# A change to a kernel

A Trainium2 kernel in raw Bass. Each change is traced through the code before it is run; then its result is given, and at the end why.

## The inputs

From the reference program:

~~~python
kernel_name = 'mk_conv_preact_d2_conv_nchw64_25e247'
~~~

The reference program's inputs, by name, type and shape:

~~~text
x: float32 [16, 64, 112, 112]
L0_conv_conv_w: float32 [4, 64, 64, 3, 3]
L0_conv_att_w1: float32 [16, 64]
L0_conv_att_w2: float32 [4, 16]
L1_conv_w1: float32 [2, 4, 16, 16]
L1_conv_w2: float32 [2, 4, 16, 16]
L1_conv_b1: float32 [2, 4, 16]
L1_conv_b2: float32 [2, 4, 16]
~~~

## The kernel

This version passes the check below. Parts that the changes do not touch are left out, as marked.

~~~python
import concourse.bass as bass
from concourse import mybir
from contextlib import ExitStack
import numpy as np
B, C, H, W = 16, 64, 112, 112
NEXP = 4
HID = 16
HW = H * W
PC = 32
UNITS = C // PC
HALF = H // 2
GROUP_N = 2 * HW
# ... lines 13 to 16 left out
NS1 = PC // 2
# ... lines 18 to 22 left out
EG = 4
NE = PC // EG
CH = 8
NCH = HALF // CH
CK = CH * W
RG = 4
NR = PC // 2 // RG
RB = NB * 64
TLC = 8
NTL = PC // TLC
LW = 128
SPILL = LW - W
S5 = 5.0
EPS = 1e-5
def _constants():
    h0 = np.array([-0.0017578125, 0.0, 0.022265625, -0.046875, -0.0482421875, 0.296875, 0.55546875, 0.296875,
                   -0.0482421875, -0.046875, 0.022265625, 0.0, -0.0017578125])
    h1 = np.array([-7.06261e-05, 0.0, 0.0013419, -0.0018834, -0.0071568, 0.023856, 0.0556431, -0.0516881,
                   -0.2997576, 0.5594308, -0.2997576, -0.0516881, 0.0556431, 0.023856, -0.0071568, -0.0018834,
                   0.0013419, 0.0, -7.06261e-05]).astype(np.float32).astype(np.float64)
    g0 = h1 * np.where(np.arange(19) % 2 == 1, 1.0, -1.0)
    g1 = h0 * np.where(np.arange(13) % 2 == 0, -1.0, 1.0)
    def matrix(f):
        n, p = H, (len(f) - 1) // 2
        m = np.zeros((n, n))
        for o in range(n):
            for t, v in enumerate(f):
                k = o + t - p
                k = -1 - k if k < 0 else (2 * n - 1 - k if k >= n else k)
                m[k, o] += v
        return m
    H0, H1, G0, G1 = (matrix(f) for f in (h0, h1, g0, g1))
    P = H0 @ G0
    def split(m):
        hi = m.astype(np.float16)
        return hi, (m - hi.astype(np.float64)).astype(np.float16)
    par = np.concatenate([np.arange(0, H, 2), np.arange(1, H, 2)])
    c = {}
    h1h, h1l = split(S5 * H1)
    c["colf"] = np.concatenate([(S5 * H0).astype(np.float16), h1h, h1l], 1)
    c["rowf"] = np.concatenate([(S5 * H0).astype(np.float16)[:, par], h1h[:, par], h1l[:, par]], 1)
# ... lines 64 to 70 stand in the diff
    ihh = np.zeros((2, 64, 2, 2, H), np.float16)
    for q in (0, 1):
        ihh[0, :HALF, 0, q], ihh[0, :HALF, 1, q], ihh[1, :HALF, 0, q] = g0h[q::2], g0l[q::2], g1h[q::2]
    c["ihh"] = ihh.reshape(128, 4 * H)
    e, o = np.zeros(H), np.zeros(H)
    e[0::2], o[1::2] = 1, 1
# ... lines 77 to 90 stand in the diff
    c["m1s"] = np.concatenate([np.repeat(np.tile(m1[hp].reshape(2, 4), (PC, 1)), PC, 1) for hp in (0, 1)], 1)
    c["m1s"] = np.tile(c["m1s"], (2, 1)).astype(np.float32)
    m2 = np.zeros((2, 2, 2, 2))
    m2[0, 0], m2[0, 1] = [[s, s], [s, -s]], [[-s, s], [s, s]]
    m2[1, 0], m2[1, 1] = [[s, s], [-s, s]], [[-s, s], [-s, -s]]
    m2 = np.repeat(m2.reshape(4, 2, 1, 2), PC, 2).reshape(4, 4 * PC)
    c["m2s"] = np.repeat(m2, PC, 0).astype(np.float32)
    ch = np.arange(128) % C
    c["selg"] = ((ch[:, None] // 2 == ch[None] // 2) / 4.0).astype(np.float32)
    c["selc"] = ((ch[:, None] == ch[None]) / 2.0).astype(np.float32)
    c["diag"] = (ch[:, None] == np.arange(C)[None]).astype(np.float32)
    pg = (np.arange(UNITS)[None] * PC + (np.arange(128) % C // 2)[:, None]) // 2
    c["pick"] = (pg[:, :, None] == np.arange(C // 2)).astype(np.float32).reshape(128, UNITS * C // 2)
    p32 = np.arange(C)[:, None]
    gs = ((p32 % 4 == 0) & (p32 // 4 == np.arange(PC // 2)[None])).astype(np.float32)
    c["gsel"] = np.tile(gs, (1, UNITS))
    c["half"] = np.full((128, 1), -0.5, np.float32)
    return c, dict(mix=float(h0.sum() * h1.sum()), hh=float(h1.sum() ** 2), low=float((h0.sum() * g0.sum()) ** 2))
CONSTS, SUMS = _constants()
def dynconv_dtcwt_kernel(nc, A, out):
    fp32, fp16 = mybir.dt.float32, mybir.dt.float16
    ALU, ACT, AX = mybir.AluOpType, mybir.ActivationFunctionType, mybir.AxisListType
    ctx = ExitStack()
# ... lines 114 to 120 stand in the diff
        stat_loads = ("selg", "selc", "diag", "half", "aw1", "aw2")
# ... lines 122 to 136 stand in the diff
        TLw = sb("TL", [H, 2, PC * W + SPILL], fp16)
        TL = TLw[:, :, 0:PC * W].rearrange("p a (c w) -> p a c w", w=W)
        Y2w = sb("Y2", [128, 4 * PC * W + SPILL], fp16)
        Y2 = Y2w[:, 0:4 * PC * W].rearrange("p (a b c w) -> p a b c w", a=2, b=2, c=PC)
        x0 = Y2w[:].bitcast(fp32)[:, 0:HALF * W]
        Y1w = sb("Y1", [128, 2 * PC * W + SPILL], fp16)
        Y1 = Y1w[:, 0:2 * PC * W].rearrange("p (a c w) -> p a c w", a=2, c=PC)
        squares = Y1w[0:W, :].bitcast(fp32)
        sq = squares[:, 0:2 * ROWS * C].rearrange("p (s n) -> p s n", s=2)
        acc = squares[:, 2 * ROWS * C:3 * ROWS * C]
        Z = sb("Z", [128, 2, 2, JG, ZW], fp16)
        rt = sb("rt", [128, 2 * JG, NB, HALF], fp32)
        R = sb("R", [128, 2, 2, 2 * JG, RB], fp16)
# ... lines 150 to 155 stand in the diff
        w16 = sb("w16", [128, 2, TAPS], fp16)
        bst = sb("bst", [128, 2 * NCH, 6], fp32)
        sm = sb("sm", [128, 32], fp32)
        gst = sb("gst", [128, 2, C // 2], fp32)
        gcol = sb("gcol", [128, 8, UNITS], fp32)
        junk = sb("junk", [128, C // 2], fp32)
        crow = sb("crow", [128, C], fp32)
        scol = sb("scol", [128, UNITS], fp32)
        shift16 = sb("shift16", [128, 2, UNITS], fp16)
        b1s = sb("b1s", [128, 2, UNITS], fp32)
        m0d = sb("m0d", [C, C], fp32)
        gd = sb("gd", [C, 2, C // 2], fp32)
        hb = k["m2s"][0:HID, :]
        MEAN, EX2, GM, GE2, CM, VAR, RS, POOL, SD = (sm[:, i:i + 1] for i in range(9))
        LOG, MX, NMX, SUM, RSUM, EXPD, AW = (sm[:, 10:14], sm[:, 14:15], sm[:, 15:16], sm[:, 16:17], sm[:, 17:18],
# ... lines 171 to 177 stand in the diff
            rp_full rp_hi rp_lo tl_done i1_done i_hi i_lo f_done o_ready""".split()
        S = {n: ctx.enter_context(nc.semaphore(n)) for n in names}
        xc_in = [ctx.enter_context(nc.semaphore(f"xc_in{s}")) for s in range(2)]
        xs_in = [ctx.enter_context(nc.semaphore(f"xs_in{s}")) for s in range(2)]
        x0_in = [ctx.enter_context(nc.semaphore(f"x0_in{q}")) for q in range(NCH)]
        o_out = [ctx.enter_context(nc.semaphore(f"o_out{s}")) for s in range(2)]
        block = ctx.enter_context(nc.Block())
        def bands(slot, part):
            return R[:, slot, part, :, :].rearrange("p j (b n) -> p j b n", b=NB)[:, :, :, 0:HALF]
        xin = A["x"].rearrange("b c (f n) -> b f c n", f=2)
        outv = out.rearrange("b c h w -> b h c w")
        A_MOMENTS, A_VARIANCE, A_POOLED, A_HIDDEN, A_LOGITS, A_LINKS = 2, 6, 8, 9, 12, 21
        G_POW, G_SCALES, G_BIAS, G_ROWS, G_LINKS, N_SETUP = 9, 13, 15, 17, 19, 6
        S1_BANKS, I_BANKS, F_BANKS = (2, 3, 4, 6), (0, 2), (4, 5)
        NEXT_BANKS = (7, 6)
        Y_BANKS, Y_LAST = (4, 7), (5, 6)
        Z_BANKS, Z_SECOND = 0, 6
        XS_CHUNKS = (NCH - NCH // 2, NCH // 2)
        def next_steps(e):
# ... lines 197 to 202 left out
        def _(sp):
            def load_chunk(n, q):
                for f in range(2):
                    c0 = (q % NCH) * CK
                    sp.dma_start(xc[64 * f:64 * f + 64, q % 2, :],
                                 xin[bass.ds(n, 1), f, :, c0:c0 + CK].rearrange("a c n -> (a c) n"))\
                      .then_inc(xc_in[q % 2], 16)
            def measure_loads(n, nn):
                for q in range(NCH + 1):
                    if q >= 2:
                        sp.wait_ge(S["bst_done"], nn * 2 * NCH + 2 * (q - 1))
                    else:
                        sp.wait_ge(S["chunk_lo"], nn * NCH - 1 + q)
                    load_chunk(n, q)
            def stack_chunk(nn, q):
                sp.wait_ge(S["chunk_lo"], nn * NCH + q + 1)
                for part in range(2):
                    for f in range(2):
                        r0 = 1 + f * HALF + q * CH
                        sp.dma_start(xs[64 * part:64 * part + 64, r0:r0 + CH, :],
                                     xring[64 * f:64 * f + 64, q % 2, part, :, :]).then_inc(xs_in[q % 2], 16)
            def split_loads(n, nn):
                sp.wait_ge(S["bst_done"], (nn + 1) * 2 * NCH)
# ... lines 226 to 231 left out
            def store(n, u, p):
                def one(e, o, t):
                    sp.wait_ge(S["o_ready"], u * NE + e + 1)
                    sp.dma_start(outv[bass.ds(n, 1), :, bass.ds(e * EG + p * PC, EG), :].rearrange("a h c w -> (a h) c w"),
                                 O[:, o % 2, :, :]).then_inc(o_out[o % 2], 16)
                pairs(sp, 0, NE, one)
            for s in range(2):
                sp.sem_inc(o_out[s], 16)
            sp.dma_start(xc[:, 0, 0:512], A["m1raw"]).then_inc(S["weights_in"], 16)
            sp.dma_start(rt[:, :, :, :].rearrange("p a b c -> p (a b c)")[:, 0:256], A["m2raw"]).then_inc(S["weights_in"], 16)
            for name in first_loads:
                sp.dma_start(k[name][:], A[name]).then_inc(S["weights_in"], 16)
            for q in range(NCH):
                for f in range(2):
                    sp.dma_start(x0[64 * f:64 * f + 64, q * CK:(q + 1) * CK], xin[0, f, :, q * CK:(q + 1) * CK])\
                      .then_inc(x0_in[q], 16)
            for name in stat_loads:
                sp.dma_start(k[name][:], A[name]).then_inc(S["stats_in"], 16)
            for name in late_loads:
                sp.dma_start(k[name][:], A[name]).then_inc(S["consts_in"], 16)
# ... lines 252 to 257 stand in the diff
                store(b, b * UNITS, 0)
                split_loads(nxt, b + 1)
                store(b, b * UNITS + 1, 1)
            for s in range(2):
                sp.wait_ge(xs_in[s], (B + 1) * 64 * XS_CHUNKS[s])
                sp.wait_ge(o_out[s], (B * UNITS * (NE // 2) + 1) * 16)
        @block.tensor
        def _(pe):
# ... lines 266 to 272 stand in the diff
                mm(PS[:, 5, 2:3], k["selc"][:], sm[:, 0:1], start=True, stop=True).then_inc(S["groups"], 1)
            def attention_hidden(nn):
                pe.wait_ge(S["a_chain"], nn * A_LINKS + A_POOLED)
                pe.nop(nofuse=True)
                mm(PS[0:HID, 5, 4:5], k["aw1"][:], POOL[0:C, :], start=True, stop=True).then_inc(S["att1"], 1)
            def attention_logits(nn):
                pe.wait_ge(S["a_chain"], nn * A_LINKS + A_HIDDEN)
                mm(PS[:, 5, 8:8 + NEXP], hb, k["aw2"][:], start=True, stop=True).then_inc(S["logits"], 1)
            def channel_sums(kk, first=False, last=False):
                for part in range(2):
                    i = mm(PS[:, 0, :], ones16[0:W, :], x1[:, part, :, bass.ds(kk * ROWS, ROWS)],
                       start=first and part == 0, stop=last and part == 1, skip_group_check=True)
                return i
            def conv_bank(kk, slot):
                n, last = 0, 6 * (ROWS + 2) - 1
                for row in range(ROWS + 2):
                    lo, hi = max(row - 2, 0), min(row, ROWS - 1)
                    for dx in range(3):
                        w0 = (dx * 3 + lo - (row - 2)) * C
                        for part in range(2):
                            i = mm(PS[:, 6 + slot, lo * C:(hi + 1) * C], xsw[:, bass.ds((kk * ROWS + row) * WP + dx, LW)],
                                   w16[:, part, w0:w0 + (hi - lo + 1) * C], start=(n == 0), stop=(n == last),
                                   skip_group_check=True)
                            n += 1
                i.then_inc(S["conv_done"], 1)
            def column_step(u, p, s, bank, depth):
# ... lines 299 to 301 left out
                o = PS[:, bank, 0:448].rearrange("p (n c q) -> p n c q", c=2, q=2)
                for j in range(2):
                    ch = s * 2 + (p * PC + j)
                    mm(o[:, :, j, :], x1_channel(0, ch), k["colf"][:, 0:224], start=(j == 0), stop=False,
                       skip_group_check=True)
                    mm(o[:, 56:112, j, :], x1_channel(0, ch), k["colf"][:, 224:336], start=False, stop=False,
                       skip_group_check=True)
                    i = mm(o[:, :, j, :], x1_channel(1, ch), k["colf"][:, 0:224], start=False, stop=(j == 1),
                           skip_group_check=True)
                i.then_inc(S["s1_done"], 1)
            def row_step(u, g, used=None, banks=Z_BANKS, lo_wait=None):
                if used is not None:
                    pe.wait_ge(S["z_lo"], u * NG + used)
                f = k["rowf"]
                for part in range(2):
                    if part and lo_wait is not None:
                        pe.wait_ge(S["t_lo"], lo_wait)
                    for jp in range(JG):
                        low, high = (T[:, part, lh, bass.ds(g * (2 * JG) + 2 * jp, 2), :, :]
                                     .rearrange("p j c q -> p (j c q)") for lh in range(2))
                        o = PS[:, banks + jp, :]
                        mm(o[:, 0:112], low, f[:, 112:224], start=(part == 0), stop=False, skip_group_check=True)
                        if part == 0:
                            mm(o[:, 0:112], low, f[:, 224:336], start=False, stop=False, skip_group_check=True)
                        i = mm(o[:, 112:336], high, f[:, 0:224], start=False, stop=(part == 1), skip_group_check=True)
                        if part == 0:
                            mm(o[:, 224:336], high, f[:, 224:336], start=False, stop=False, skip_group_check=True)
                i.then_inc(S["s2_done"], 1)
            def mix1(u, p, g, slot, reuse):
# ... lines 331 to 333 left out
                for n, (dpart, wpart, hp) in enumerate((d, w, q) for d, w in HI_LO for q in range(2)):
                    if n == 4:
                        pe.wait_ge(S["z_lo"], u * NG + g + 1)
                    for jj in range(2):
                        r = slice(64 * jj, 64 * jj + 64)
                        mv = Z[r, slot, dpart, :, :].rearrange("p j (b q i) -> p j b q i", b=NB, q=2)[:, :, :, hp, :]
                        i = mm(PS[:, 2 + jj, 0:JG * RW], m1w[r, p, hp, wpart, :], mv, start=(n == 0), stop=(n == 5))
                i.then_inc(S["m1_done"], 1)
            def mix2(u, p, g, slot, reuse, banks=Y_BANKS):
# ... lines 343 to 346 left out
                def halves(dpart, wpart):
                    for jj in range(2 * JG):
                        o1 = PS[:, banks[1], 0:256].rearrange("p (c w) -> p c w", w=4 * JG)[:, :, 2 * jj:2 * jj + 2]
                        for hp in range(2):
                            mm(o1[64 * hp:64 * hp + 64], R[:, slot, dpart, jj, 0:64], m2w[:, p, wpart, 64 * hp:64 * hp + 64],
                               start=(jj == 0 and dpart + wpart == 0), stop=(jj == 2 * JG - 1 and dpart == 1),
                               skip_group_check=True)
                def full(dpart, wpart):
                    for jj in range(2 * JG):
                        o2 = PS[:, banks[0], :].rearrange("p (q w) -> p q w", w=4 * JG)[:, :, 2 * jj:2 * jj + 2]
                        i = mm(o2, R[:, slot, dpart, jj, 64:192], m2w[:, p, wpart, :],
                               start=(jj == 0 and dpart + wpart == 0), stop=(jj == 2 * JG - 1 and dpart == 1),
                               skip_group_check=True)
# ... lines 360 to 368 left out
            def rows_low(u, e):
                if e >= 2:
                    pe.wait_ge(S["i_hi"], u * NE + e - 1)
                    pe.wait_ge(S["i_lo"], u * NE + e - 1)
                for c in range(EG):
                    a, ch = 224 * (c % 2), e * EG + c
                    for n, (dpart, f) in enumerate(HI_LO):
                        mm(PS[:, I_BANKS[e % 2] + c // 2, a:a + 112], TLw[:, dpart, bass.ds(ch * W, LW)], RP[:, f, ch // 2, :],
                           start=(c % 2 == 0 and n == 0), stop=False, skip_group_check=True)
            def rows_high(u, e):
                for c in range(EG):
                    a, ch, bank = 224 * (c % 2), e * EG + c, I_BANKS[e % 2] + c // 2
                    lo, hi = PS[:, bank, a:a + 112], PS[:, bank, a + 112:a + 224]
                    for dpart in range(2):
                        mm(lo, Y1w[:, bass.ds((dpart * PC + ch) * W, LW)], k["ilh"][:], start=False, stop=False, skip_group_check=True)
                    n = 0
                    for hp in range(2):
                        for dpart, f in HI_LO:
                            n += 1
                            i = mm(hi, Y2w[:, bass.ds(((dpart * 2 + hp) * PC + ch) * W, LW)], k["ihh"][:, f * 224 + hp * 112:f * 224 + hp * 112 + 112],
                                   start=False, stop=(n == 6 and c % 2 == 1), skip_group_check=True)
                i.then_inc(S["i1_done"], 1)
            def cols_residual(u, p, e):
# ... lines 392 to 403 stand in the diff
                for c in range(EG):
                    for dpart, band, f in ((0, 0, 0), (0, 0, 112), (1, 0, 0), (0, 1, 224), (1, 1, 224)):
                        n0 = ((dpart * EG + c) * 2 + band) * H
                        i = mm(PS[:, F_BANKS[e % 2], 112 * c:112 * c + 112], Iw[:, e % 2, n0:n0 + LW],
                               k["icol"][:, f:f + 112], start=False,
                               stop=(band == 1 and dpart == 1 and c == EG - 1), skip_group_check=True)
                i.then_inc(S["f_done"], 1)
            def shift_sums(nn):
                pe.wait_ge(S["g_chain"], nn * G_LINKS + G_SCALES)
                for p in range(UNITS):
                    for n, (dpart, wpart, hp) in enumerate((d, w, q) for d, w in HI_LO for q in range(2)):
                        i = mm(PS[:, 5, 2 * C + p:2 * C + p + 1], m1w[0:64, p, hp, wpart, :], shift16[0:64, dpart, p:p + 1],
                               start=(n == 0), stop=(n == 5), skip_group_check=True)
                i.then_inc(S["shift_sums"], 1)
            def mixing(u, p, sums, early, between):
                if p == 0:
                    pe.wait_ge(S["t_hi"], (u + 1) * NS1)
                    row_step(u, 0, lo_wait=(u + 1) * NS1)
                row_step(u, 1, banks=Z_SECOND)
# ... lines 423 to 450 left out
            def inverse(u, p, small, small_read, next_image=None):
# ... lines 452 to 458 left out
                for e in range(NE - 1):
# ... lines 460 to 470 left out
                    if e == 0:
                        small_read()
                    cols_residual(u, p, e + 1)
                    if p == 1 and e == 0:
                        cols_bands(u, e)
                if p == 0:
                    pe.wait_ge(S["t_hi"], (u + 2) * NS1)
                    row_step(u + 1, 0, lo_wait=(u + 2) * NS1)
                else:
                    next_image()
                cols_bands(u, NE - 1)
            def chunk_in(n, q):
                pe.wait_ge(xs_in[q % 2], n * (64 * XS_CHUNKS[q % 2]) + 64 * (q // 2 + 1))
            def first_bank(n):
                pe.wait_ge(S["a_chain"], (n + 1) * A_LINKS)
                chunk_in(n, 0)
                chunk_in(n, 1)
                conv_bank(0, 0)
            group_moments(0)
# ... lines 490 to 496 stand in the diff
            with pe.Fori(0, B) as b:
                u0, u1 = b * UNITS, b * UNITS + 1
                chunk_in(b, 2)
                conv_bank(1, 1)
                for kk in (2, 3):
                    chunk_in(b, kk + 1)
                    if kk == 2:
                        pe.wait_ge(S["x1_lo"], b * NCONV + 1)
                    conv_bank(kk, kk % 2)
                    pe.wait_ge(S["x1_lo"], b * NCONV + kk)
                    channel_sums(kk - 2, first=(kk == 2))
                def conv(kk, o, t):
                    conv_bank(kk, o)
                    pe.wait_ge(S["x1_lo"], b * NCONV + kk)
                    channel_sums(kk - 2)
                chunk_in(b, NCH - 2)
                chunk_in(b, NCH - 1)
                pe.nop(nofuse=True)
                pairs(pe, 4, NCONV, conv)
                channel_sums(NCONV - 2)
                pe.wait_ge(S["m0_diag"], b + 1)
                mm(PS[:, 5, 0:C], ones32[0:C, :], m0d[:], start=True, stop=True)
# ... lines 519 to 523 left out
                for r in range(ROWS):
                    i = mm(PS[:, 1, 0:C], ones32[:], acc[:, r * C:(r + 1) * C], start=(r == 0), stop=(r == ROWS - 1))
# ... lines 526 to 528 left out
                def scale_row():
                    pe.wait_ge(S["g_chain"], b * G_LINKS + G_ROWS)
                    mm(PS[:, 5, C:2 * C], ones32[0:C, :], gd[:, :, :].rearrange("p a g -> p (a g)"), start=True,
# ... lines 532 to 540 left out
        def _(act):
            copy = nc.scalar.copy
            def conv(b, kk, slot, reuse, last=False):
                act.wait_ge(S["conv_done"], b * NCONV + kk + 1)
                hi = copy(x1[:, 0, :, bass.ds(kk * ROWS, ROWS)], PS[0:W, 6 + slot, :].rearrange("p (r c) -> p c r", r=ROWS))
# ... lines 546 to 551 left out
            def t_hi(u, s, bank):
                act.wait_ge(S["s1_done"], u * NS1 + s + 1)
                copy(T[:, 0, :, :, bass.ds(s * 2, 2), :].rearrange("p l v c q -> p (l v) (c q)"),
                     PS[0:H, bank, 0:448].rearrange("p (n m) -> p n m", m=4)).then_inc(S["t_hi"], 1)
# ... lines 556 to 561 left out
            def r_full(u, p, g, reuse=True):
# ... lines 563 to 565 left out
                for i, c0, c1 in ((0, 0, 2 * HALF), (1, 2 * HALF, NB * HALF)):
                    ins = nc.scalar.activation(rt[:, :, :, :].rearrange("p (j q) b i -> p q j (b i)", j=JG)[:, :, :, c0:c1],
                                               PS[:, 2:4, 0:JG * RW].rearrange("p q (j n) -> p q j n", j=JG)[:, :, :, c0:c1],
                                               ACT.Relu, bias=b1s[:, i, p:p + 1])
                ins.then_inc(S["r_full"], 1)
            def y_hi(u, g, banks=Y_BANKS):
                act.wait_ge(S["m2_done"], u * NG + g + 1)
                w = bass.ds(g * (4 * JG), 4 * JG)
                copy(Y2[:, 0, :, :, w], PS[:, banks[0], :].rearrange("p (q c w) -> p q c w", q=2, w=4 * JG))\
                    .then_inc(S["y2_hi"], 1)
                copy(Y1[:, 0, :, w], PS[:, banks[1], 0:256].rearrange("p (c w) -> p c w", w=4 * JG))\
                    .then_inc(S["y_hi"], 1)
            def rp_hi(u, r):
                act.wait_ge(S["rp_full"], u * NR + r + 1)
                copy(RP[:, 0, bass.ds(r * RG, RG), :].rearrange("p g h -> p (g h)"), lt[:].rearrange("p g h -> p (g h)"))\
                    .then_inc(S["rp_hi"], 1)
            def i_hi(u, e):
                act.wait_ge(S["i1_done"], u * NE + e + 1)
                if e >= 2:
                    act.wait_ge(S["f_done"], u * NE + e - 1)
                copy(I[:, e % 2, 0, :, :, :].rearrange("p (a c) l h -> p a (c l h)", a=2),
                     PS[0:W, I_BANKS[e % 2]:I_BANKS[e % 2] + 2, 0:448])\
                    .then_inc(S["i_hi"], 1)
            def ring_hi(nn, q, slot, source, stacked):
                act.wait_ge(S["chunk_norm"], nn * NCH + q + 1)
                if stacked is not None:
                    act.wait_ge(xs_in[slot], (nn * XS_CHUNKS[slot] + stacked) * 64)
                copy(xring[:, slot, 0, :, 1:1 + W], source.rearrange("p (r w) -> p r w", r=CH))\
                    .then_inc(S["chunk_hi"], 1)
# ... lines 595 to 615 left out
                pairs(act, 2, NG, step, unroll=4, skip=1)
                r_full(u, p, NG - 1)
                y_hi(u, NG - 2)
                y_hi(u, NG - 1, Y_LAST)
                if p == 0:
                    t_hi(u + 1, 0, NEXT_BANKS[0])
            def inverse(u, p, small):
                i_hi(u, 0)
                for e in range(NE - 1):
                    if p == 0:
                        for s in next_steps(e)[:2]:
                            t_hi(u + 1, s, NEXT_BANKS[s % 2])
                    i_hi(u, e + 1)
                    if p == 0:
                        for s in next_steps(e)[2:]:
                            t_hi(u + 1, s, NEXT_BANKS[s % 2])
                    if e == 0:
                        small()
            def expo(nn):
# ... lines 635 to 643 stand in the diff
                if q == 1:
                    expo(0)
            act.wait_ge(S["consts_in"], 16 * len(late_loads))
            with act.Fori(0, B) as b:
                conv(b, 0, 0, False)
                conv(b, 1, 1, False)
                pairs(act, 2, NCONV - 2, lambda kk, o, t: conv(b, kk, o, True))
                conv(b, NCONV - 2, 0, True)
                conv(b, NCONV - 1, 1, True, True)
                u0, u1 = b * UNITS, b * UNITS + 1
                for s in range(NS1):
                    t_hi(u0, s, S1_BANKS[s % 4])
                act.wait_ge(S["g_chain"], b * G_LINKS + G_SCALES)
                mixing(u0, 0, b + 1, lambda: act.wait_ge(S["g_chain"], b * G_LINKS + G_BIAS))
                inverse(u0, 0, lambda: None)
                mixing(u1, 1, b + 1, None)
                inverse(u1, 1, lambda: expo(b + 1))
        @block.vector
        def _(dve):
            v = nc.vector
            def tt(o, a, b_, op):
                return v.tensor_tensor(o, a, b_, op)
# ... lines 666 to 678 left out
            def measure(nn, g, slot, half, count):
                if half == 0:
                    dve.wait_ge(xc_in[slot], ((nn - 1) * NCH + count) * 32)
                v.bn_stats(bst[:, bass.ds(g, 1), :].rearrange("p a n -> p (a n)"),
                           xc[:, slot, half * (CK // 2):(half + 1) * (CK // 2)]).then_inc(S["bst_done"], 1)
            def normalise(nn, slot, count):
                dve.wait_ge(xc_in[slot], ((nn - 1) * NCH + count) * 32)
                v.tensor_scalar(xc[:, slot, :], xc[:, slot, :], GM, RS, ALU.subtract, ALU.mult)\
                    .then_inc(S["chunk_norm"], 1)
            def moments(nn, link):
                dve.wait_ge(S["bst_done"], (nn + 1) * 2 * NCH)
# ... lines 690 to 692 left out
            def variance(nn, link):
                dve.wait_ge(S["groups"], nn + 1)
                link(lambda: v.tensor_copy(sm[:, 2:5], PS[:, 5, 0:3]))
                link(lambda: v.scalar_tensor_tensor(TM, GM, GM, GE2, ALU.mult, ALU.subtract))
                link(lambda: v.tensor_scalar(TM, TM, -1.0, 0.0, ALU.mult, ALU.max))
                link(lambda: v.tensor_scalar_add(VAR, TM, EPS))
            def pooled(nn, link):
                dve.wait_ge(S["pow0"], nn + 1)
                link(lambda: tt(SD, VAR, RS, ALU.mult))
                link(lambda: v.tensor_scalar(POOL, CM, GM, RS, ALU.subtract, ALU.mult))
# ... lines 703 to 710 left out
            def kernel_steps(nn, link):
# ... lines 712 to 717 left out
                ops += [lambda: v.scalar_tensor_tensor(mid, k["diag"][:], SD, mid, ALU.mult, ALU.add),
                        lambda: v.tensor_copy(w16[:, 0, :], wc[:]),
                        lambda: tt(w16[:, 1, :], wc[:], w16[:, 0, :], ALU.subtract)]
# ... lines 721 to 723 left out
            def gn1_steps(b, link):
# ... lines 725 to 736 left out
                link(lambda: tt(VR, MU, MU, ALU.mult))
# ... lines 738 to 745 left out
                link(lambda: tt(VR, SQ, VR, ALU.subtract))
# ... lines 747 to 751 left out
                link(lambda: tt(SHIFT, MU, RSTD, ALU.mult))
                link(lambda: v.tensor_scalar_mul(scol[:], RSTD, 1.0 / (S5 * S5)))
                yield
                link(lambda: v.tensor_copy(shift16[:, 0, :], SHIFT))
                link(lambda: tt(shift16[:, 1, :], SHIFT, shift16[:, 0, :], ALU.subtract))
# ... lines 757 to 764 left out
            def gn1_columns(link):
                sel = k["gsel"][:].rearrange("p (u g) -> p u g", u=UNITS)
                for i in range(2):
                    link(lambda: tt(gd[:, i, :].rearrange("p (u g) -> p u g", u=UNITS), sel,
                                    gcol[0:C, 3 + i, :].unsqueeze(2).to_broadcast([C, UNITS, PC // 2]), ALU.mult))
# ... lines 770 to 776 left out
            def conv(b, kk, slot, last=False):
# ... lines 778 to 781 left out
                r = bass.ds(kk * ROWS, ROWS)
                tt(x1[:, 1, :, r], PS[0:W, 6 + slot, :].rearrange("p (r c) -> p c r", r=ROWS), x1[:, 0, :, r],
                   ALU.subtract).then_inc(S["x1_lo"], 1)
            def t_lo(u, s, bank):
                dve.wait_ge(S["t_hi"], u * NS1 + s + 1)
                hi, lo = (T[:, i, :, :, bass.ds(s * 2, 2), :].rearrange("p l v c q -> p (l v) (c q)") for i in range(2))
                tt(lo, PS[0:H, bank, 0:448].rearrange("p (n m) -> p n m", m=4), hi, ALU.subtract)\
                    .then_inc(S["t_lo"], 1)
            def z_lo(u, p, g, slot, banks=Z_BANKS):
                dve.wait_ge(S["z_hi"], u * NG + g + 1)
                v.scalar_tensor_tensor(Z[:, slot, 1, :, :], PS[:, banks:banks + JG, 0:ZW], scol[:, p:p + 1],
                                       Z[:, slot, 0, :, :], ALU.mult, ALU.subtract).then_inc(S["z_lo"], 1)
# ... lines 794 to 798 left out
            def y_lo(u, g, banks=Y_BANKS):
                dve.wait_ge(S["y2_hi"], u * NG + g + 1)
                w = bass.ds(g * (4 * JG), 4 * JG)
                hi, lo = (Y2[:, i, :, :, w] for i in range(2))
                tt(lo, PS[:, banks[0], :].rearrange("p (q c w) -> p q c w", q=2, w=4 * JG), hi, ALU.subtract)
                dve.wait_ge(S["y_hi"], u * NG + g + 1)
                hi, lo = (Y1[:, i, :, w] for i in range(2))
                tt(lo, PS[:, banks[1], 0:256].rearrange("p (c w) -> p c w", w=4 * JG), hi, ALU.subtract)\
                    .then_inc(S["y_lo"], 1)
            def rp_full(u, p, r, reuse=True):
                if reuse:
                    dve.wait_ge(S["rp_lo"], u * NR + r)
                g0 = r * RG + p * (PC // 2)
                tt(lt[:], k["lowf"][:].unsqueeze(1).to_broadcast([H, RG, H]),
                   gst[0:H, 0, bass.ds(g0, RG)].unsqueeze(2).to_broadcast([H, RG, H]), ALU.mult)\
                    .then_inc(S["rp_full"], 1)
            def i_lo(u, e):
                dve.wait_ge(S["i_hi"], u * NE + e + 1)
                hi, lo = (I[:, e % 2, i, :, :, :].rearrange("p (a c) l h -> p a (c l h)", a=2) for i in range(2))
                tt(lo, PS[0:W, I_BANKS[e % 2]:I_BANKS[e % 2] + 2, 0:448], hi, ALU.subtract).then_inc(S["i_lo"], 1)
            def output(u, p, e):
                dve.wait_ge(S["f_done"], u * NE + e + 1)
                dve.wait_ge(o_out[e % 2], (u * (NE // 2) + (e // 2 + 1)) * 16)
                c0 = p * PC + e * EG
                v.scalar_tensor_tensor(O[:, e % 2, :, :],
                                       PS[0:H, F_BANKS[e % 2], 0:EG * W].rearrange("p (c w) -> p c w", c=EG),
                                       1.0 / (S5 * S5), crow[0:H, c0:c0 + EG].unsqueeze(2).to_broadcast([H, EG, W]),
                                       ALU.mult, ALU.add).then_inc(S["o_ready"], 1)
            def mixing(u, p, nn, scales, between):
# ... lines 828 to 857 left out
                tt(bands(1, 1), rt[:, :, :, :], bands(1, 0), ALU.subtract).then_inc(S["r_lo"], 1)
                y_lo(u, NG - 2)
                y_lo(u, NG - 1, Y_LAST)
                if p == 0:
                    t_lo(u + 1, 0, NEXT_BANKS[0])
            def inverse(u, p, small):
                if p == 1:
                    small(-1)
                i_lo(u, 0)
                if p == 0:
                    small(-1)
                for e in range(NE - 1):
                    if p == 0:
                        for s in next_steps(e)[:2]:
                            t_lo(u + 1, s, NEXT_BANKS[s % 2])
                    i_lo(u, e + 1)
                    if p == 0:
                        for s in next_steps(e)[2:]:
                            t_lo(u + 1, s, NEXT_BANKS[s % 2])
                    output(u, p, e)
                    small(e)
                if p == 0:
# ... lines 880 to 885 stand in the diff
            def slink(ins):
                n_setup[0] += 1
                ins.then_inc(S["setup_chain"], 1)
                dve.wait_ge(S["setup_chain"], n_setup[0])
            dve.wait_ge(S["weights_in"], 16 * (len(first_loads) + 2))
            raw = xc[:, 0, 0:512].rearrange("p (u n) -> p u n", u=UNITS)
            raw2 = rt[:, :, :, :].rearrange("p a b c -> p (a b c)")[:, 0:256].rearrange("p (u n) -> p u n", u=UNITS)
            tt(bias, k["b2u"][:].unsqueeze(1).to_broadcast([64, C // EG, H]),
               k["b2"][:].unsqueeze(2).to_broadcast([64, C // EG, H]), ALU.mult).then_inc(S["bias_image"], 1)
            for r, signs, w in ((raw, "m1s", [m1w[:, :, :, i, :].rearrange("p u q n -> p (u q) n") for i in range(2)]),
                                (raw2, "m2s", [m2w[:, :, i, :] for i in range(2)])):
                n = k[signs].shape[1]
                slink(tt(r, r, k[signs][:].unsqueeze(1).to_broadcast([128, UNITS, n]), ALU.mult))
                r = r.rearrange("p u (q n) -> p (u q) n", n=128)
                slink(v.tensor_copy(w[0], r))
                slink(tt(w[1], r, w[0], ALU.subtract))
            assert n_setup[0] == N_SETUP
# ... lines 903 to 909 stand in the diff
                    part = x0[:, q * CK:(q + 1) * CK]
                    v.tensor_scalar(part, part, GM, RS, ALU.subtract, ALU.mult).then_inc(S["chunk_norm"], 1)
                hidden(0, link)
                logits(0, link)
                dve.wait_ge(S["consts_in"], 16 * len(late_loads))
                for _ in kernel_steps(0, link):
                    pass
                link.last()
            for g in range(2 * NCH):
                if g % 2 == 0:
                    dve.wait_ge(x0_in[g // 2], 32)
                v.bn_stats(bst[:, g, :], x0[:, g * (CK // 2):(g + 1) * (CK // 2)]).then_inc(S["bst_done"], 1)
            dve.wait_ge(S["stats_in"], 16 * len(stat_loads))
            setup_attention(chain("a_chain", A_LINKS, 0))
            with dve.Fori(0, B) as b:
                u0, u1, nn = b * UNITS, b * UNITS + 1, b + 1
                v.tensor_scalar(m0d[:], k["diag"][0:C, :], GM[0:C, :], None, ALU.mult).then_inc(S["m0_diag"], 1)
                pairs(dve, 0, NCONV - 2, lambda kk, o, t: conv(b, kk, o))
                conv(b, NCONV - 2, 0)
# ... lines 929 to 937 left out
                def rows():
# ... lines 939 to 944 left out
                mixing(u0, 0, nn, (columns, rows), lambda: None)
# ... lines 946 to 967 left out
        def _(pool):
# ... lines 969 to 981 left out
            def r_lo(u, g, slot):
                pool.wait_ge(S["r_hi"], u * NG + g + 1)
                v.tensor_tensor(bands(slot, 1), rt[:, :, :, :], bands(slot, 0), ALU.subtract).then_inc(S["r_lo"], 1)
            def ring_lo(nn, q, slot, source):
                pool.wait_ge(S["chunk_hi"], nn * NCH + q + 1)
                v.tensor_tensor(xring[:, slot, 1, :, 1:1 + W], source.rearrange("p (r w) -> p r w", r=CH),
                                xring[:, slot, 0, :, 1:1 + W], ALU.subtract).then_inc(S["chunk_lo"], 1)
            def rp_lo(u, r):
                pool.wait_ge(S["rp_hi"], u * NR + r + 1)
                o = bass.ds(r * RG, RG)
                v.tensor_tensor(RP[:, 1, o, :].rearrange("p g h -> p (g h)"), lt[:].rearrange("p g h -> p (g h)"),
                                RP[:, 0, o, :].rearrange("p g h -> p (g h)"), ALU.subtract).then_inc(S["rp_lo"], 1)
            def low_copy(u, n):
# ... lines 995 to 997 left out
                for part in range(2):
                    ins = v.tensor_copy(TL[:, part, cs, :].rearrange("p c (v q) -> p c v q", q=2),
                                        T[:, part, 0, :, cs, :].rearrange("p v c q -> p c v q"))
                ins.then_inc(S["tl_done"], 1)
            def next_low(u):
                for n in range(NTL):
                    pool.wait_ge(S["i1_done"], u * NE + (n + 1) * (TLC // EG))
                    low_copy(u + 1, n)
            def mixing(u, p, nn):
                r_lo(u, 0, 0)
                def step(g, o, t, first=False):
                    r_lo(u, g - 1, (o + 1) % 2)
                    if first:
                        rp_lo(u, 0)
                        if p == 1:
                            ring_lo(nn, 0, 0, xc[:, 1, :])
                    if o == 2:
                        rp_lo(u, t + 1)
                    if p == 1 and o % 2 == 1:
                        e = o // 2
                        ring_lo(nn, t * 2 + 1 + e, 1 - e, xc[:, e, :])
                for o in range(4):
                    step(2 + o, o, 0, o == 0)
                    if p == 0:
                        low_copy(u, o)
                pairs(pool, 2, NG, step, unroll=4, skip=1)
            v.memset(xs[:, 0, :], 0.0)
            v.memset(xsw[:, (H + 1) * WP:], 0.0)
            v.memset(x1w[:, 2 * C * H:], 0.0)
            v.memset(TLw[:, :, PC * W:], 0.0)
            v.memset(Y2w[:, 4 * PC * W:], 0.0)
            v.memset(Y1w[:, 2 * PC * W:], 0.0)
            v.memset(Iw[:, :, 4 * EG * H:], 0.0)
            for col in (0, W + 1):
                for slot in range(2):
                    ins = v.memset(xring[:, slot, :, :, col].rearrange("p a r -> p (a r)"), 0.0)
            ins.then_inc(S["pads"], 1)
            v.memset(R[:, 0, :, :, :].rearrange("p b c d -> p (b c d)"), 0.0)
            v.memset(R[:, 1, :, :, :].rearrange("p b c d -> p (b c d)"), 0.0).then_inc(S["pads"], 1)
            power("pow0", "a_chain", A_VARIANCE, RS, VAR, k["half"][:])
            for q in range(NCH):
                ring_lo(0, q, q % 2, x0[:, q * CK:(q + 1) * CK])
            with pool.Fori(0, B) as b:
                conv(b, 0, 0, True)
                conv(b, 1, 1)
                pairs(pool, 2, NCONV, lambda kk, o, t: conv(b, kk, o))
                power("pow1", "g_chain", b * G_LINKS + G_POW, gcol[:, 3, :], gcol[:, 2, :],
                      k["half"][:].to_broadcast([128, UNITS]))
                for p in range(UNITS):
                    u = b * UNITS + p
                    mixing(u, p, b + 1)
                    if p == 0:
                        power("pow0", "a_chain", (b + 1) * A_LINKS + A_VARIANCE, RS, VAR, k["half"][:])
                        next_low(u)
def _layout(a):
# ... lines 1053 to 1055 left out
    d["x"] = np.ascontiguousarray(x).reshape(B, C, HW)
    t = cw.transpose(2, 0, 4, 3, 1)[:, :, :, ::-1, :].reshape(C, NEXP * TAPS)
    d["cw"] = np.concatenate([t, t], 0)
    d["aw1"], d["aw2"] = a["L0_conv_att_w1"].T, a["L0_conv_att_w2"].T
    m1 = np.zeros((2, PC, 2, UNITS, 2, 2, 2, PC), np.float32)
    m2 = np.zeros((2, 2, PC, UNITS, 2, PC, 2), np.float32)
    bs = w1.shape[2]
    for u in range(UNITS):
        for q in range(PC // bs):
            s, blk = slice(q * bs, q * bs + bs), u * (PC // bs) + q
# ... lines 1066 to 1070 left out
    d["m1raw"], d["m2raw"] = m1.reshape(128, UNITS * 256), m2.reshape(128, UNITS * 128)
    d["b1"] = np.stack([np.tile(b1.reshape(2, C)[:, u * PC:(u + 1) * PC].reshape(-1), 2) for u in range(UNITS)], 1)
    bb = b2.reshape(2, C // EG, EG)
    d["b2"] = np.stack([bb[q % 2, :, cc] for _ in range(4) for cc in range(EG) for q in range(4)], 0)
    return {n: np.ascontiguousarray(v) for n, v in d.items()}
def kernel(**inputs):
# ... lines 1077 to 1082 left out
    out = nc.dram_tensor("out", (B, C, H, W), mybir.dt.float32, kind="ExternalOutput").ap()
# ... lines 1084 to 1086 left out
~~~

## The check

Each version is built for the chip and then run in the instruction-level simulator with its race detector on. The run must end, and the outputs must be finite and agree with the reference within bounds. A version can fail by a data race, a semaphore race, a deadlock, NaN or inf, wrong values, a read of memory that it has not written, or a refusal by the build. The simulator fills memory that was never written with NaN and refuses most reads of bytes that still belong to an earlier tile.

## Change 1, to the kernel above

~~~diff
--- before.py
+++ after.py
@@ -64,7 +64,7 @@
     c["lowf"] = P.astype(np.float32)
     g0h, g0l = split(S5 * G0)
     g1h = (S5 * G1).astype(np.float16)
-    c["icol"] = np.concatenate([g0h, g0l, g1h, (S5 * S5 * np.eye(H)).astype(np.float16)], 1)
+    c["icol"] = np.concatenate([g0h, g0l, g1h], 1)
     flh = np.zeros((128, H), np.float16)
     flh[:HALF], flh[64:64 + HALF] = g1h[0::2], g1h[1::2]
     c["ilh"] = flh
@@ -77,14 +77,14 @@
     s = 1 / np.sqrt(2.0)
     u = [G1.T @ e, G1.T @ e, G0.T @ e, G0.T @ e]
     t = [(G0 + G1).T @ e, (G0 + G1).T @ o, G1.T @ e, G1.T @ o]
-    uc, v = np.zeros((64, H), np.float32), np.zeros((64, EG, W), np.float16)
+    uc, rest = np.zeros((64, H), np.float32), np.zeros((128, W), np.float16)
+    rest[0:H] = S5 * S5 * np.eye(H)
     for part in range(4):
-        for cc in range(EG):
-            for q in range(4):
-                r = 16 * part + 4 * cc + q
-                uc[r] = S5 * 2 * s * u[q]
-                v[r, cc] = split(S5 * t[q])[part % 2]
-    c["b2u"], c["b2v"] = uc, v.reshape(64, EG * W)
+        for q in range(4):
+            for cc in range(EG):
+                uc[16 * part + 4 * cc + q] = S5 * 2 * s * u[q]
+            rest[H + 4 * part + q] = split(S5 * t[q])[part % 2]
+    c["b2u"], c["irest"] = uc, rest
     m1 = np.zeros((2, 2, 2, 2))
     m1[0, 0], m1[0, 1] = [[s, s], [s, s]], [[-s, s], [-s, s]]
     m1[1, 0], m1[1, 1] = [[-s, s], [s, -s]], [[-s, -s], [s, s]]
@@ -114,7 +114,7 @@
     with ctx:
         def sb(name, shape, dt):
             return ctx.enter_context(nc.sbuf_tensor(name, shape, dt))
-        loads = ("colf", "rowf", "lowf", "icol", "ilh", "ihh", "b2u", "b2v", "m1s", "m2s", "selg", "selc", "diag",
+        loads = ("colf", "rowf", "lowf", "icol", "ilh", "ihh", "b2u", "irest", "m1s", "m2s", "selg", "selc", "diag",
                  "pick", "gsel", "half", "b1", "b2", "aw1", "aw2", "cw")
         k = {name: sb("k_" + name, list(A[name].shape), A[name].dtype) for name in loads}
         first_loads = ("m1s", "m2s", "b2u", "b2")
@@ -122,15 +122,14 @@
         late_loads = [name for name in loads if name not in first_loads + stat_loads]
         m1w = sb("m1w", [128, UNITS, 2, 2, 128], fp16)
         m2w = sb("m2w", [128, UNITS, 2, 128], fp16)
-        b2U = sb("b2U", [64, C // EG, H], fp16)
         ones16 = sb("ones16", [128, 128], fp16)
         ones32 = sb("ones32", [W, 128], fp32)
         xc = sb("xc", [128, 2, CK], fp32)
         xring = sb("xring", [128, 2, 2, CH, WP], fp16)
         xsw = sb("xs", [128, (H + 2) * WP + SPILL], fp16)
         xs = xsw[:, 0:(H + 2) * WP].rearrange("p (a w) -> p a w", w=WP)
-        x1w = sb("x1", [W, 2 * C * H + SPILL], fp16)
-        x1 = x1w[:, 0:2 * C * H].rearrange("p (a c h) -> p a c h", a=2, c=C)
+        x1w = sb("x1", [128, 2 * C * H + SPILL], fp16)
+        x1 = x1w[0:W, 0:2 * C * H].rearrange("p (a c h) -> p a c h", a=2, c=C)
         T = sb("T", [H, 2, 2, W // 2, PC, 2], fp16)
         bias = T[0:64].rearrange("p a l v c q -> p (a l v c q)").bitcast(fp32)[:, 0:C // EG * H]\
             .rearrange("p (g h) -> p g h", h=H)
@@ -150,6 +149,7 @@
         lt = sb("lt", [H, RG, H], fp32)
         RP = sb("RP", [H, 2, PC // 2, H], fp16)
         Iw = sb("I", [W, 2, 4 * EG * H + SPILL], fp16)
+        bias_parts = Iw[0:64, 0, 0:4 * EG * H].rearrange("p (g h) -> p g h", h=H)
         I = Iw[:, :, 0:4 * EG * H].rearrange("p s (a c l h) -> p s a c l h", a=2, c=EG, l=2)
         O = sb("O", [H, 2, EG, W], fp32)
         wc = sb("wc", [128, TAPS], fp32)
@@ -171,7 +171,7 @@
                                              sm[:, 20:24], sm[:, 24:28])
         TM = sm[:, 9:10]
         PS = ctx.enter_context(nc.psum_tensor("PS", [128, 8, 512], fp32))
-        names = """weights_in stats_in consts_in bst_done pads setup_chain bias_image bias_hi bias_rest bias_lo chunk_norm chunk_hi chunk_lo
+        names = """weights_in stats_in consts_in bst_done pads setup_chain bias_image bias_hi bias_rest bias_lo bias_rows chunk_norm chunk_hi chunk_lo
             a_chain groups pow0 att1 logits expd
             conv_done x1_lo sq_done acc_done x1_last sums_done sumsq_done m0_diag g_chain pow1 scale_row
             shift_sums s1_done t_hi t_lo s2_done z_hi z_lo m1_done r_full r_hi r_lo m2_done y2_hi y_hi y_lo
@@ -252,6 +252,12 @@
             sp.wait_ge(S["pads"], 1)
             for q in range(NCH):
                 stack_chunk(0, q)
+            sp.wait_ge(S["bias_lo"], 1)
+            rows = x1w[:, 0:C * H].rearrange("p (g c h) -> p g c h", c=EG, h=H)
+            for part in range(4):
+                for c in range(EG):
+                    sp.dma_start(rows[H + 4 * part:H + 4 * part + 4, :, c, :],
+                                 bias_parts[16 * part + 4 * c:16 * part + 4 * c + 4, :, :]).then_inc(S["bias_rows"], 16)
             with sp.Fori(0, B) as b:
                 nxt = (b + 1) % B
                 measure_loads(nxt, b + 1)
@@ -266,7 +272,7 @@
             mm = nc.tensor.matmul
             HI_LO = ((0, 0), (0, 1), (1, 0))
             def x1_channel(part, ch):
-                return x1w[:, bass.ds((part * C + ch) * H, LW)]
+                return x1w[0:W, bass.ds((part * C + ch) * H, LW)]
             def group_moments(nn):
                 pe.wait_ge(S["a_chain"], nn * A_LINKS + A_MOMENTS)
                 mm(PS[:, 5, 0:2], k["selg"][:], sm[:, 0:2], start=True, stop=True)
@@ -392,12 +398,12 @@
                 if e >= 2:
                     pe.wait_ge(S["o_ready"], u * NE + e - 1)
                 bank = F_BANKS[e % 2]
-                mm(PS[0:H, bank, 0:EG * W], b2U[:, p * NE + e, :], k["b2v"][:], start=True, stop=False,
-                   skip_group_check=True)
                 for c in range(EG):
-                    for dpart in range(2):
-                        mm(PS[:, bank, 112 * c:112 * c + 112], x1_channel(dpart, p * PC + e * EG + c),
-                           k["icol"][:, 336:448], start=False, stop=False, skip_group_check=True)
+                    ch = p * PC + e * EG + c
+                    mm(PS[:, bank, 112 * c:112 * c + 112], x1w[:, bass.ds(ch * H, LW)], k["irest"][:], start=(c == 0), stop=False,
+                       skip_group_check=True)
+                    mm(PS[:, bank, 112 * c:112 * c + 112], x1_channel(1, ch), k["irest"][0:W, :], start=False, stop=False,
+                       skip_group_check=True)
             def cols_bands(u, e):
                 pe.wait_ge(S["i_hi"], u * NE + e + 1)
                 pe.wait_ge(S["i_lo"], u * NE + e + 1)
@@ -490,7 +496,7 @@
             attention_hidden(0)
             attention_logits(0)
             pe.wait_ge(S["setup_chain"], N_SETUP)
-            pe.wait_ge(S["bias_lo"], 1)
+            pe.wait_ge(S["bias_rows"], 16 * 4 * EG)
             pe.wait_ge(S["consts_in"], 16 * len(late_loads))
             pe.wait_ge(S["pads"], 2)
             first_bank(0)
@@ -635,9 +641,9 @@
                 act.wait_ge(S["a_chain"], nn * A_LINKS + A_LOGITS)
                 nc.scalar.activation(EXPD, LOG, ACT.Exp, bias=NMX, accum_out=SUM).then_inc(S["expd"], 1)
             act.wait_ge(S["bias_image"], 1)
-            copy(b2U[:], bias).then_inc(S["bias_hi"], 1)
+            copy(bias_parts, bias).then_inc(S["bias_hi"], 1)
             act.wait_ge(S["bias_rest"], 1)
-            copy(b2U[32:64, :, :], bias[32:64]).then_inc(S["bias_lo"], 1)
+            copy(bias_parts[32:64], bias[32:64]).then_inc(S["bias_lo"], 1)
             act.wait_ge(S["pads"], 1)
             for q in range(NCH):
                 ring_hi(0, q, q % 2, x0[:, q * CK:(q + 1) * CK], q // 2 if q >= 2 else None)
@@ -880,6 +886,7 @@
                     z_lo(u + 1, 1, 0, 0)
                 output(u, p, NE - 1)
                 small(NE - 1)
+            v.memset(x1w[96:128, C * H:C * H + SPILL], 0.0)
             v.memset(ones16[:], 1.0)
             v.memset(ones32[:], 1.0)
             n_setup = [0]
@@ -903,7 +910,7 @@
             def setup_attention(link):
                 moments(0, link)
                 dve.wait_ge(S["bias_hi"], 1)
-                tt(bias[32:64], bias[32:64], b2U[32:64, :, :], ALU.subtract).then_inc(S["bias_rest"], 1)
+                tt(bias[32:64], bias[32:64], bias_parts[32:64], ALU.subtract).then_inc(S["bias_rest"], 1)
                 variance(0, link)
                 pooled(0, link)
                 for q in range(NCH):
~~~

### Trace

1. The hunks, in the diff's order.
 - `icol` loses its last 112 columns (448 to 336).
 - `b2v` is replaced by `irest`, [128, 112] fp16. `b2u` is filled by the same index formula.
 - `loads` swaps the name.
 - `b2U` is dropped. `x1w` grows from W to 128 partitions, and `x1` becomes `x1w[0:W, ...]`.
 - `bias_parts` is a view of `Iw` slot 0, partitions 0..63, columns 0..1791.
 - A semaphore `bias_rows` is added.
 - SP issues 16 DMAs from `bias_parts` into `x1w` partitions 112..127.
 - `x1_channel` is restricted to 0:W.
 - `cols_residual` uses one K=128 and one K=112 matmul per channel, in banks 4 and 5.
 - PE waits on `bias_rows` instead of `bias_lo`.
 - ACT and DVE setup use `bias_parts`.
 - DVE gets a memset of `x1w[96:128, 7168:7184]`.

2. `icol`: does any use still pass column 336? `cols_bands` takes f in 0, 112, 224, ending at 336. The only printed use of 336:448 was in `cols_residual` and is removed. Closed.

3. `irest` contents. Rows 0..111 hold 25 times the identity, exact in fp16. Rows `H + 4 * part + q` run from 112 (part 0, q 0) to 127 (part 3, q 3), each `split(S5 * t[q])[part % 2]`. The old `v` had the same value at row 16*part+4*cc+q, nonzero only in column block cc. `uc[16*part+4*cc+q]` is the old value. The swapped loop nest reaches the same rows.

4. Does each channel get the right bias rows? `rows = x1w[:, 0:C*H]` is viewed as g, c, h with c=4, h=112, so channel = 4g+c and g runs to 15. The DMA writes `rows[H+4*part : +4, :, c, :]`, shape [4, 16, 112], from `bias_parts[16*part+4*c : +4, :, :]`, also [4, 16, 112].
 - First: partitions 112..115, c=0, from 0..3.
 - Middle (part 2, c=1): 120..123, from 36..39.
 - Last (part 3, c=3): 124..127, from 60..63.
 The reader uses `ch = p*PC + e*EG + c`, so g = 8p+e, matching the old `b2U[:, p*NE+e, :]`. The old product summed 16 nonzero rows for block cc; the new one sums the same 16. The high/low split also agrees: parts 0,1 hold the high bias and parts 2,3 the remainder, against high and low `t` by part%2. The four products are preserved.

5. Are those DMAs legal? Partitions come from the leading dimension alone; later steps are 448 and 1 elements, inside the row. This satisfies the Trainium skill's rule on DMA access patterns ("DMA: Bandwidth & Descriptors"). No destination element is named twice. The dtype is fp16 on both sides, so no cast is asked of the hardware-generated queue.

6. Is the source complete when SP reads it? ACT does `copy(bias_parts, bias)` then `bias_hi`; DVE waits `bias_hi` ≥ 1, subtracts partitions 32..63, and increments `bias_rest`; ACT waits, copies partitions 32..63, and increments `bias_lo`. SP does `sp.wait_ge(S["bias_lo"], 1)`. The first copy precedes through the `bias_hi`/`bias_rest` chain and the second through its own increment. Both inputs of the DVE subtract start at partition 32, so no quadrant mismatch appears. The view fits: 16*112 = 1792 = 4*EG*H.

7. Can `Iw` be overwritten while the DMAs read it? Pool's memset covers columns 1792 onward, disjoint. The first `i_hi` writes slot 0 after `i1_done`, a PE increment. PE passes `pe.wait_ge(S["bias_rows"], 16*4*EG)`, which is 256, before `first_bank(0)`. Sixteen DMAs add 16 each, exactly 256. Only that full total is waited for, so partial completion of several DMAs cannot satisfy it. This closes both the WAR on `Iw` and the RAW on `x1w` rows.

8. Does the later SP position close a cycle? SP reaches the DMAs after seven `stack_chunk` calls, needing `chunk_lo` 1..7. These come from Pool `ring_lo`, then ACT `ring_hi`, then DVE `chunk_norm`. DVE before that needs `groups` (PE's `group_moments(0)`, ahead of the new wait) and `pow0` from Pool. ACT at q=1 calls `expo(0)`, whose chain needs PE's `attention_hidden(0)` and `attention_logits(0)`, both also before the new wait. ACT's `xs_in` waits come from SP's earlier stack DMAs. SP's `bias_lo` wait follows long after ACT posted it, before its ring loop. Nothing there needs work after PE's `bias_rows` wait. No cycle.

9. Which bytes does the K=128 weight read cover? `x1w[:, ch*112 : ch*112+128]`. For ch=0, columns 0..127; for ch=31, 3472..3599, spilling into channel 32; for ch=63, 7056..7183. Partitions 112..127 are DMA-filled through 7167. Is 7168..7183 left NaN there? `v.memset(x1w[96:128, C*H:C*H+SPILL], 0.0)` writes exactly those 16 columns; 96 is a quadrant start. Partitions 0..111 there are part 1 of channel 0, written by the `x1_lo` operations, as the earlier weight reads already used.

10. Does that memset damage real data on partitions 96..111? It is the first DVE compute instruction, while the DVE `x1_lo` write comes inside the image loop after many semaphore links. Real values replace the zeros. PE's view of the memset is covered by `setup_chain` reaching 6, incremented by later DVE instructions; the Trainium skill ("PSUM") describes the VectorE queue as strict FIFO, with attached increments firing at completion. Further, `m0_diag` and `x1_lo` waits intervene. The bias DMAs write columns below 7168, so no WAW exists with it.

11. Do later images destroy the bias rows? ACT and DVE convolution stores go through `x1`, partitions 0..111. The bias rows persist. For the next image, `next_image()` comes after all `cols_residual` calls in PE order, and ACT's new write waits on `conv_done`; no residual read is overtaken. Part 1 of channel 63 reads up to 14352, covered by `v.memset(x1w[:, 2*C*H:], 0.0)`.

12. PSUM accumulation. At c=0 the first matmul has start true, clearing bank bits across all four quadrants because M=128. The low-part matmul adds to columns 0..111. At c=1, columns 112..223 have clear bits and are overwritten, then added to; c=3 ends at 448, inside the bank. `cols_bands` adds later. The old start matmul wrote 112 partitions, also touching the last quadrant, so no other quadrant is newly entered. The removed matmul carried no wait; the `o_ready` wait remains above. K=112 and K=128 both pair with moving operands starting at partition 0.

13. Image scale: stationary column m is h and moving column n is w, so 25*x[w,h] lands at [h,w], with the bias outer product beside it. Precision is unchanged. Space falls, as `b2U` and `b2v` go and a taller `x1w` reserves no more per partition. Input packing for `irest` lies in omitted lines; the constants otherwise load by name, so no fault is shown.

14. Weighing: no printed line gives a fault. The riskiest new access is the K=128 read of `x1w` partitions 112..127, including the spill of channel 63. The 256-count `bias_rows` wait and the DVE memset close it. The remaining risk is an omitted use of `x1w`, `Iw` or the old constant. The forecast is a pass.

Verdict before the run: it passes the check (chance of passing: 90 in 100).

### Result

The version passed the check. It also gave the right result on a Trainium2 chip.

## Why change 1 passed

A near version failed with a data race:

~~~text
RaceCondition: Serialization hazard (Pool instruction with Q7 core 6 writing SBUF partitions 96-111 then Pool instruction with Q7 core 0 writing SBUF partitions 96-111): the earlier instruction is Pool instruction #7 and engine Pool is only synchronized with Pool instructions through #4 when the current instruction issues; two Q7 cores both reading, or both writing, the same 16 SBUF partitions at the same time can corrupt data and hang the Pool engine (seen on trn2 hardware). Make the Pool engine wait for the earlier instruction's completion before it issues the current one.
Earlier instruction:
I-6210 :  PL Memset out=[dt.float16@x1_set+14336:[[14352, 128], [1, 16]]] mode=Const constant=0 
[cut]
~~~

From that version to this one:

~~~diff
--- before.py
+++ after.py
@@ -887,4 +887,5 @@
                 output(u, p, NE - 1)
                 small(NE - 1)
+            v.memset(x1w[96:128, C * H:C * H + SPILL], 0.0)
             v.memset(ones16[:], 1.0)
             v.memset(ones32[:], 1.0)
@@ -1031,5 +1032,4 @@
             v.memset(xsw[:, (H + 1) * WP:], 0.0)
             v.memset(x1w[:, 2 * C * H:], 0.0)
-            v.memset(x1w[96:128, C * H:C * H + SPILL], 0.0)
             v.memset(TLw[:, :, PC * W:], 0.0)
             v.memset(Y2w[:, 4 * PC * W:], 0.0)
~~~

The weakest place is the 16-column spill that the new K=128 read of channel 63 reaches: `x1w[:, bass.ds(ch * H, LW)]` covers columns 7056..7183, and partitions 112..127 are DMA-filled only through 7167. `v.memset(x1w[96:128, C * H:C * H + SPILL], 0.0)` fills 7168..7183, here issued on DVE ahead of the `slink` instructions. PE waits for `setup_chain` to reach `N_SETUP` before its image loop.

The near version issued the same memset on Pool, directly after `v.memset(x1w[:, 2 * C * H:], 0.0)`. The message names that one (I-6210, offset 14336, 16 columns) as the earlier instruction. The later one is cut off, but it has core 0 writing partitions 96..111, and among the printed Pool memsets only the moved line starts at partition 96. The columns differ; the clash is over partitions. Counted from the operand's start partition, core 6 of the full-height memset and core 0 of the one starting at 96 both write 96..111, with no completion wait between them.

The deciding rule, from the message, is that two Q7 cores must not write the same 16 partitions at once. DVE has no Q7 cores. The Pool setup memsets still printed all start at partition 0, so each partition group keeps its core. The hazard is real on trn2; this version ran correctly there, while no chip run of the near version is shown.

The trace in hindsight. The forecast was right. Step 9 decided it, finding that the spill 7168..7183 is filled by the memset, and step 10 ordered that write before PE's read. The trace did not ask why the memset sits on DVE, nor compare Q7 cores among the Pool memsets, so it missed the near version's hazard. The pass settles, for the checker, step 8's finding of no cycle, step 7's 256-count and step 13's unseen packing of `irest`. Step 11 rested partly on left-out lines, since the printed loop of `inverse` calls `cols_residual` only for `e + 1` and the call for block 0 is not printed.

To carry over. When a memset of a partial partition range is added to a setup sequence, check which engine issues it. On Pool, count Q7 cores from each operand's start partition and look for an unwaited neighbour that gives the same 16 partitions to another core, even when the columns are disjoint.
